# A change to a kernel

A Trainium2 kernel in raw Bass. Each change is traced through the code before it is run; then its result is given, and at the end why.

## The inputs

From the reference program:

~~~python
kernel_name = 'mk_conv_seq_d4_conv_nchw256_r4_bf6723'
~~~

The reference program's inputs, by name, type and shape:

~~~text
x: float32 [16, 64, 32, 32]
L0_conv_w_qkv: float32 [768, 64]
L0_conv_w_proj: float32 [64, 256]
L0_conv_b_proj: float32 [64]
L0_conv_g1: float32 [64]
L0_conv_beta1: float32 [64]
L0_conv_g2: float32 [64]
L0_conv_beta2: float32 [64]
L0_conv_w1: float32 [256, 64]
L0_conv_b1: float32 [256]
L0_conv_w2: float32 [64, 256]
L0_conv_b2: float32 [64]
L1_conv_w1: float32 [64, 64, 3, 3]
L1_conv_g1: float32 [64]
L1_conv_b1: float32 [64]
L1_conv_m1: float32 [64]
L1_conv_v1: float32 [64]
L1_conv_w2: float32 [64, 64, 3, 3]
L1_conv_g2: float32 [64]
L1_conv_b2: float32 [64]
L1_conv_m2: float32 [64]
L1_conv_v2: float32 [64]
L2_conv_weight: float32 [1, 64, 1, 1]
L2_conv_bias: float32 [1, 64, 1, 1]
L3_conv_ln_w: float32 [64]
L3_conv_ln_b: float32 [64]
L3_conv_W_in: float32 [256, 64]
L3_conv_conv_w: float32 [128, 4]
L3_conv_conv_b: float32 [128]
L3_conv_W_x: float32 [36, 128]
L3_conv_W_dt: float32 [128, 4]
L3_conv_b_dt: float32 [128]
L3_conv_A_log: float32 [128, 16]
L3_conv_Dp: float32 [128]
L3_conv_W_out: float32 [64, 128]
~~~

## The kernel

This version passes the check below. Parts that the changes do not touch are left out, as marked.

~~~python
from contextlib import ExitStack
import concourse.bass as bass
from concourse import mybir
ALU = mybir.AluOpType
ACT = mybir.ActivationFunctionType
F32 = mybir.dt.float32
BF16 = mybir.dt.bfloat16
AX_X = mybir.AxisListType.X
P = 128
NB, C, IMG = 16, 64, 32
S = IMG * IMG
HALF = S // 2
PAIRS = NB // 2
EPS = 1e-5
DMA = 16
# ... lines 16 to 24 left out
def layer_norm_phase(nc, sem, x_d, gain, shift, mean_m, out_d):
    with ExitStack() as ctx:
        sb = lambda name, shape, dt=F32: ctx.enter_context(nc.sbuf_tensor(name, shape, dt))
# ... lines 28 to 31 left out
        xn = sb("ln_xn", [P, FLIGHT, S])
# ... lines 33 to 36 left out
        consts_in, eps_set, mean_done, xc_done, sq_done, var_done, ln_done, rstd_done, xhat_done, xn_done, xn_free = (
            sem(f"ln_{n}") for n in ("consts_in", "eps_set", "mean_done", "xc_done", "sq_done", "var_done",
                                     "ln_done", "rstd_done", "xhat_done", "xn_done", "xn_free"))
        x_in = [sem(f"ln_x_in{n}") for n in range(FLIGHT // 2)]
        stored = [sem(f"ln_stored{n}") for n in range(FLIGHT // 2)]
# ... lines 42 to 46 left out
        def _(sp):
            def load(i, u):
                sp.wait_ge(xc_done, FLIGHT * i + u + 1)
                sp.dma_start(x[:, u, :], xv[bass.ds(FLIGHT * i + u, 1)].rearrange("a p s -> (a p) s")).then_inc(x_in[u // 2], DMA)
# ... lines 51 to 117 left out
def attention_phase(nc, sem, xn_d, wqkvT, ident_bf, attn_d):
# ... lines 119 to 136 left out
        found, at = [], 0
# ... lines 138 to 157 left out
        same = [u for u in UNITS[stage] if (u[1] == "max") == is_max]
# ... lines 159 to 162 left out
        at = UNITS[stage].index(unit)
# ... lines 164 to 170 left out
    with ExitStack() as ctx:
        sb = lambda name, shape, dt=F32: ctx.enter_context(nc.sbuf_tensor(name, shape, dt))
        ps = lambda name, shape: ctx.enter_context(nc.psum_tensor(name, shape, F32))
        xn = sb("at_xn", [P, S])
        w = sb("at_w", [P, 3 * INNER])
        ident = sb("at_ident", [P, P], BF16)
# ... lines 177 to 181 left out
        KH = sb("at_KH", [P, 2, S], BF16)
# ... lines 183 to 200 left out
        def hs(h):
            return slice(h * HALF, (h + 1) * HALF)
# ... lines 203 to 219 left out
        def _(sp):
# ... lines 221 to 223 left out
            def load_x(b):
                for rows in (slice(0, C), slice(C, P)):
                    sp.dma_start(xn[rows, :], xn_d[bass.ds(b, 1)].rearrange("a c s -> (a c) s")).then_inc(xn_in, DMA)
# ... lines 227 to 381 left out
        def _(act):
# ... lines 383 to 389 left out
            def period(grp, par, stage):
                for s in range(STEPS):
                    half, kb = divmod(s, KB)
                    if stage != "lead":
# ... lines 394 to 397 left out
                        for pair in range(2):
                            act.wait_ge(sc_ready, 2 * (STEPS * grp + s) + pair + 1)
                            two = slice(2 * pair, 2 * pair + 2)
# ... lines 401 to 494 left out
def feed_forward_conv_phase(nc, sem, attn_d, x_d, wpT, b_proj, g2, beta2, w1T, b1, w2T, b2, mean_m,
# ... lines 496 to 498 left out
    M = FF // P
    PADDED = IMG + 2
    KH = 3
    with ExitStack() as ctx:
        sb = lambda name, shape, dt=F32: ctx.enter_context(nc.sbuf_tensor(name, shape, dt))
# ... lines 504 to 507 left out
        cw = sb("fc_cw", [P, 2, 2 * KH, C])
        cols = sb("fc_cols", [P, 12])
# ... lines 510 to 524 left out
        res = sb("fc_res", [P, 2, S])
# ... lines 526 to 531 left out
            sem(f"fc_{n}") for n in ("cleared", "eps_set", "first_in", "consts_in", "vectors_in", "bn_ln", "bn_inv", "bn_tmp", "bn_done", "proj_done", "y_done",
                                     "mean_done", "yc_done", "sq_done", "var_done", "ln_done", "rstd_done", "xhat_done",
                                     "yn_done", "ff1_done", "relu_done", "ff2_done", "y2_done", "pad1_first", "pad1_second",
                                     "conv1_done", "c1_done", "pad2_second",
                                     "conv2_done", "res_done", "out_done", "out_free", "total_done"))
        in_sem = [sem(f"fc_in{u}") for u in range(2)]
        stored = [sem(f"fc_stored{u}") for u in range(2)]
# ... lines 539 to 544 left out
        def hs(h):
            return slice(h * HALF, (h + 1) * HALF)
# ... lines 547 to 563 left out
        def _(sp):
            sp.dma_start(wp[:], wpT.rearrange("(g p) c -> p g c", p=P)).then_inc(first_in, DMA)
            sp.dma_start(mm[:], mean_m).then_inc(first_in, DMA)
            def load(i, u):
                sp.wait_ge(y_done, 2 * i + u + 1)
                sp.wait_ge(proj_done, 2 * i + u + 1)
                for b in range(2):
                    for g in range(GROUPS):
                        sp.dma_start(att[:, u, b, g, :], av[bass.ds(2 * i + u, 1), b, g].rearrange("a q s -> (a q) s"))\
                            .then_inc(in_sem[u], DMA)
                sp.dma_start(x[:, u, :], xv[bass.ds(2 * i + u, 1)].rearrange("a p s -> (a p) s")).then_inc(in_sem[u], DMA)
# ... lines 575 to 587 left out
        def _(pe):
# ... lines 589 to 594 left out
            def conv(dst, src, n, u, h):
                for t in range(2 * KH):
                    y0, x0 = h * IMG // 2 + t % KH, 2 * (t // KH)
                    for b in range(2):
                        m = nc.tensor.matmul(dst[u][rows(b), hs(h)], cw[:, n, t, :],
                                             src[:, u, b, y0:y0 + IMG // 2, x0:x0 + IMG],
                                             start=(t == 0), stop=(t == 2 * KH - 1))
                return m
# ... lines 603 to 662 left out
        def _(act):
# ... lines 664 to 675 left out
            def deviations_and_hidden(i, u):
# ... lines 677 to 680 left out
                for t in range(2 * M):
                    act.wait_ge(ff1_done, (2 * i + u) * 2 * M + t + 1)
                    nc.scalar.activation(hid[:, u, t // M, t % M, :], (B, A)[t % 2][u][:], ACT.Relu,
                                         bias=b1c[:, t % M:t % M + 1]).then_inc(relu_done, 1)
# ... lines 685 to 714 left out
        def _(dve):
# ... lines 716 to 719 left out
            for n in range(2):
                nc.vector.memset(cw[C:P, n, KH:, :], 0.0).then_inc(cleared, 1)
            nc.vector.memset(total[:], 0.0).then_inc(total_done, 2)
            for n in range(2):
                dve.wait_ge(bn_inv, n + 1)
                k = 4 * n
                nc.vector.tensor_tensor(bn[:, k + 1:k + 2], bn[:, k + 1:k + 2], cols[:, k + 4:k + 5], ALU.mult).then_inc(bn_tmp, 1)
                dve.wait_ge(bn_tmp, 2 * n + 1)
                nc.vector.tensor_tensor(bn[:, k + 3:k + 4], bn[:, k + 1:k + 2], cols[:, k + 6:k + 7], ALU.mult).then_inc(bn_tmp, 1)
                dve.wait_ge(bn_tmp, 2 * n + 2)
                nc.vector.tensor_tensor(bn[:, k + 2:k + 3], cols[:, k + 5:k + 6], bn[:, k + 3:k + 4],
                                        ALU.subtract).then_inc(bn_done, 1)
            dve.wait_ge(bn_done, 2)
            def add_x(i, u):
                dve.wait_ge(proj_done, 2 * i + u + 3)
                nc.vector.scalar_tensor_tensor(out=y[:, u, :], in0=A[u][:], scalar=cols[:, 0:1], in1=x[:, u, :],
                                               op0=ALU.add, op1=ALU.add).then_inc(y_done, 1)
            def centre(i, u):
                dve.wait_ge(mean_done, 2 * i + u + 1)
                nc.vector.tensor_tensor(yc[:, u, :], y[:, u, :], B[u][:], ALU.subtract).then_inc(yc_done, 1)
            def scale(i, u):
                dve.wait_ge(rstd_done, 2 * i + u + 1)
                nc.vector.tensor_tensor(yn[:, u, :], yc[:, u, :], rstd[:, u, :], ALU.mult).then_inc(xhat_done, 1)
                dve.wait_ge(xhat_done, 2 * i + u + 1)
                nc.vector.tensor_scalar(yn[:, u, :], yn[:, u, :], cols[:, 1:2], cols[:, 2:3], ALU.mult, ALU.add)\
                    .then_inc(yn_done, 1)
            def add_y(i, u):
                dve.wait_ge(ff2_done, 2 * i + u + 1)
                nc.vector.scalar_tensor_tensor(out=y2[:, u, :], in0=B[u][:], scalar=cols[:, 3:4],
                                               in1=y[:, u, :], op0=ALU.add, op1=ALU.add).then_inc(y2_done, 1)
# ... lines 750 to 758 left out
            def a_pass(back, front):
# ... lines 760 to 769 left out
                nc.vector.scalar_tensor_tensor(out=res[:, u, :], in0=B[u][:], scalar=bn[:, 5:6],
                                               in1=y2[:, u, :], op0=ALU.mult, op1=ALU.add).then_inc(res_done, 1)
# ... lines 772 to 775 left out
                nc.vector.tensor_tensor(total[:], total[:], acc[:, u:u + 1], ALU.add).then_inc(total_done, 1)
# ... lines 777 to 780 left out
        def _(pool):
            pool.sem_inc(out_free, 2)
            for n, v in enumerate(vectors):
                pool.dma_start(cols[:, n:n + 1], for_both_images(v)).then_inc(vectors_in, DMA)
            for m in range(M):
                pool.dma_start(b1c[:, m:m + 1], b1[m * P:(m + 1) * P].rearrange("(p o) -> p o", o=1)).then_inc(vectors_in, DMA)
            for pad in (pad1, pad2):
                nc.gpsimd.memset(pad[:], 0.0).then_inc(cleared, 1)
            with pool.Fori(0, ROUNDS) as i:
                for u in range(2):
                    pool.wait_ge(out_done, 2 * i + u + 1)
                    pool.dma_start(ov[bass.ds(2 * i + u, 1)].rearrange("a p s -> (a p) s"), out[:, u, :]).then_inc(stored[u], DMA)
                    pool.wait_ge(stored[u], (i + 1) * DMA)
                    pool.sem_inc(out_free, 1)
def whitening_phase(nc, sem, x_d, total, pair_m, mask_m, ident_m, centred, wm):
    NC, ITERATIONS = 16, 5
    ROUNDS = PAIRS // 2
    with ExitStack() as ctx:
        sb = lambda name, shape, dt=F32: ctx.enter_context(nc.sbuf_tensor(name, shape, dt))
        pm = sb("wh_pair", [P, P])
        mask = sb("wh_mask", [P, P])
        ident = sb("wh_ident", [P, P])
# ... lines 803 to 812 left out
        diag = sb("wh_diag", [P, P])
# ... lines 814 to 817 left out
        consts_in, mean_sum, mean_done, xc_done, kept, turned_done, xt_done, gram_part, gram_done, pe_step, dve_step, act_step = (
            sem(f"wh_{n}") for n in ("consts_in", "mean_sum", "mean_done", "xc_done", "kept", "turned_done",
                                     "xt_done", "gram_part", "gram_done", "pe_step", "dve_step", "act_step"))
# ... lines 821 to 824 left out
        def _(sp):
            sp.dma_start(pm[:], pair_m).then_inc(consts_in, DMA)
            sp.dma_start(mask[:], mask_m).then_inc(consts_in, DMA)
            sp.dma_start(ident[:], ident_m).then_inc(consts_in, DMA)
# ... lines 829 to 833 left out
        def _(pe):
            pe.wait_ge(consts_in, 3 * DMA)
            nc.tensor.matmul(small[:, 0:1], pm[:], total[:], start=True, stop=True).then_inc(mean_sum, 1)
            pe.sem_inc(turned_done, 2)
            with pe.Fori(0, ROUNDS) as i:
                for u in range(2):
                    pe.wait_ge(xc_done, 2 * i + u + 3)
                    pe.wait_ge(xt_done, 2 * i + u + 1)
                    for k in range(S // P):
                        m = nc.tensor.transpose(turned[u][:, k * P:(k + 1) * P], xc[:, u, k * P:(k + 1) * P], ident[:])
# ... lines 844 to 863 left out
        def _(act):
            nc.scalar.preload_act_table_set("natural_log_exp_and_others")
            act.sem_inc(xt_done, 2)
            act.sem_inc(kept, 2)
            with act.Fori(0, ROUNDS) as i:
                for u in range(2):
                    act.wait_ge(xc_done, 2 * i + u + 3)
                    nc.scalar.activation(centred[:, bass.ds(2 * i + u, 1), :].rearrange("p a s -> p (a s)"), xc[:, u, :],
                                         ACT.Copy).then_inc(kept, 1)
                    act.wait_ge(turned_done, 2 * i + u + 3)
                    act.wait_ge(gram_done, 2 * i + u + 1)
                    nc.scalar.activation(xt[:, u, :], turned[u][:], ACT.Copy).then_inc(xt_done, 1)
# ... lines 876 to 880 left out
        def _(dve):
            nc.vector.memset(gram[:], 0.0).then_inc(gram_done, 2)
            dve.wait_ge(mean_sum, 1)
            nc.vector.tensor_scalar(mean[:], small[:, 0:1], 1.0 / (NB * S), None, ALU.mult).then_inc(mean_done, 1)
            dve.wait_ge(mean_done, 1)
            dve.sem_inc(xc_done, 2)
            with dve.Fori(0, ROUNDS) as i:
                for u in range(2):
# ... lines 889 to 891 left out
                    nc.vector.tensor_scalar(xc[:, u, :], x[:, u, :], mean[:, 0:1], None, ALU.subtract).then_inc(xc_done, 1)
                for u in range(2):
                    dve.wait_ge(gram_part, 2 * i + u + 1)
                    dve.wait_ge(gram_done, 2 * i + u + 2)
                    nc.vector.tensor_tensor(gram[:], gram[:], product[u][:], ALU.add).then_inc(gram_done, 1)
            dve.wait_ge(gram_done, PAIRS + 2)
            nc.vector.tensor_tensor(gram[:], gram[:], mask[:], ALU.mult).then_inc(dve_step, 1)
# ... lines 899 to 901 left out
            nc.vector.scalar_tensor_tensor(out=sigma[:], in0=small[:], scalar=1.0 / (NB * S), in1=mask[:],
                                           op0=ALU.mult, op1=ALU.mult).then_inc(dve_step, 1)
            dve.wait_ge(dve_step, 3)
            nc.vector.scalar_tensor_tensor(out=sigma[:], in0=ident[:], scalar=EPS, in1=sigma[:],
                                           op0=ALU.mult, op1=ALU.add).then_inc(dve_step, 1)
            dve.wait_ge(dve_step, 4)
            nc.vector.tensor_tensor(diag[:], sigma[:], ident[:], ALU.mult).then_inc(dve_step, 1)
            dve.wait_ge(dve_step, 5)
            nc.vector.tensor_reduce(col[:, 0:1], diag[:], AX_X, ALU.add).then_inc(dve_step, 1)
# ... lines 911 to 913 left out
            nc.vector.tensor_scalar(sn[:], sigma[:], col[:, 1:2], None, ALU.mult).then_inc(dve_step, 1)
            nc.vector.tensor_copy(pw[0][:], ident[:]).then_inc(dve_step, 1)
            for n in range(ITERATIONS):
# ... lines 917 to 920 left out
                nc.vector.tensor_scalar(half_q[:], small[:], 0.5, None, ALU.mult).then_inc(dve_step, 1)
                dve.wait_ge(dve_step, 12 + 4 * n)
                nc.vector.scalar_tensor_tensor(out=pw[0][:], in0=pw[0][:], scalar=1.5, in1=half_q[:],
                                               op0=ALU.mult, op1=ALU.subtract).then_inc(dve_step, 1)
            dve.wait_ge(dve_step, 9 + 4 * ITERATIONS)
            dve.wait_ge(act_step, 2)
            nc.vector.tensor_scalar(wm[:], pw[0][:], col[:, 3:4], None, ALU.mult).then_inc(dve_step, 1)
            dve.wait_ge(dve_step, 10 + 4 * ITERATIONS)
def whiten_norm_phase(nc, sem, x, wm, weight, bias, ln_w, ln_b, mean_m, xw_d, xn_d):
    ROUNDS = PAIRS // FLIGHT
    with ExitStack() as ctx:
        sb = lambda name, shape, dt=F32: ctx.enter_context(nc.sbuf_tensor(name, shape, dt))
        xw = sb("wn_xw", [P, FLIGHT, S])
# ... lines 934 to 936 left out
        xn = sb("wn_xn", [P, FLIGHT, S])
        mm = sb("wn_mean_m", [P, P])
        cols = sb("wn_cols", [P, 4])
# ... lines 940 to 945 left out
        stored = [sem(f"wn_stored{n}") for n in range(FLIGHT // 2)]
# ... lines 947 to 950 left out
        def _(sp):
            for n, v in enumerate((weight, bias, ln_w, ln_b)):
                sp.dma_start(cols[:, n:n + 1], for_both_images(v)).then_inc(consts_in, DMA)
            sp.dma_start(mm[:], mean_m).then_inc(consts_in, DMA)
            for dst in (xw_d, xn_d):
                sp.dma_start(dst[NB], x[0:C, 0, :]).then_inc(filled, DMA)
            sp.wait_ge(filled, 2 * DMA)
        @block.tensor
        def _(pe):
            pe.wait_ge(consts_in, 5 * DMA)
            with pe.Fori(0, ROUNDS) as i:
                for n, (src, done) in enumerate(((x, white_done), (xw, mean_done), (sq, var_done))):
                    for u in range(FLIGHT):
# ... lines 964 to 970 left out
                        for h in range(2):
                            hs = slice(h * HALF, (h + 1) * HALF)
                            m = nc.tensor.matmul(bank[u][:, hs], (wm if n == 0 else mm)[:], moving[:, hs], start=True, stop=True)
                        m.then_inc(done, 1)
        @block.scalar
        def _(act):
            nc.scalar.preload_act_table_set("natural_log_exp_and_others")
            act.wait_ge(eps_set, 1)
            act.sem_inc(ln_done, FLIGHT)
            with act.Fori(0, ROUNDS) as i:
# ... lines 981 to 983 left out
                for u in range(FLIGHT):
                    act.wait_ge(var_done, FLIGHT * i + u + 1)
                    nc.scalar.activation(rstd[:, u, :], bank[u][:], ACT.Ln, bias=eps[:]).then_inc(ln_done, 1)
# ... lines 987 to 989 left out
        def _(dve):
            nc.vector.memset(eps[:], EPS).then_inc(eps_set, 1)
            dve.wait_ge(consts_in, 5 * DMA)
            with dve.Fori(0, ROUNDS) as i:
                for u in range(FLIGHT):
                    dve.wait_ge(white_done, FLIGHT * i + u + 1)
                    dve.wait_ge(free, FLIGHT * i + u + 1)
                    nc.vector.tensor_scalar(xw[:, u, :], bank[u][:], cols[:, 0:1], cols[:, 1:2], ALU.mult, ALU.add)\
                        .then_inc(xw_done, 1)
                for u in range(FLIGHT):
                    dve.wait_ge(mean_done, FLIGHT * i + u + 1)
                    nc.vector.tensor_tensor(xc[:, u, :], xw[:, u, :], bank[u][:], ALU.subtract).then_inc(xc_done, 1)
                for u in range(FLIGHT):
                    dve.wait_ge(rstd_done, FLIGHT * i + u + 1)
                    nc.vector.tensor_tensor(xn[:, u, :], xc[:, u, :], rstd[:, u, :], ALU.mult).then_inc(xhat_done, 1)
                    dve.wait_ge(xhat_done, FLIGHT * i + u + 1)
                    nc.vector.tensor_scalar(xn[:, u, :], xn[:, u, :], cols[:, 2:3], cols[:, 3:4], ALU.mult, ALU.add)\
                        .then_inc(xn_done, 1)
        @block.gpsimd
        def _(pool):
            pool.sem_inc(free, FLIGHT)
            with pool.Fori(0, ROUNDS) as i:
                for u in range(FLIGHT):
                    pool.wait_ge(xn_done, FLIGHT * i + u + 1)
                    for dst, src in ((xw_d, xw), (xn_d, xn)):
                        pool.dma_start(view(dst)[bass.ds(FLIGHT * i + u, 1)].rearrange("a p s -> (a p) s"), src[:, u, :])\
                            .then_inc(stored[u // 2], DMA)
                    if u % 2:
                        pool.wait_ge(stored[u // 2], 4 * (i + 1) * DMA)
                        pool.sem_inc(free, 2)
def state_space_phase(nc, sem, xn_d, xw_d, w_inT, conv_w, conv_b, w_xT, w_dtT, b_dt, a_log, d_p, w_outT,
                      select_m, ident_m, rows_d, out_d):
    DI, KC = conv_w.shape
    N = a_log.shape[1]
    R = w_dtT.shape[0]
    assert DI == P and 2 * N == 32
    DEPTH = 4
    SLOTS = 8
    B_LEAD = 6
    assert N % DEPTH == 0 and N % SLOTS == 0
    with ExitStack() as ctx:
        sb = lambda name, shape, dt=F32: ctx.enter_context(nc.sbuf_tensor(name, shape, dt))
        ps = lambda name: ctx.enter_context(nc.psum_tensor(name, [P, S], F32))
        w_in = sb("ss_w_in", [P, 2 * DI])
        cw = sb("ss_cw", [P, KC])
        cols = sb("ss_cols", [P, 3])
        w_x = sb("ss_w_x", [P, 2 * N + R])
        w_dt = sb("ss_w_dt", [P, DI])
        a_neg = sb("ss_a", [P, N])
# ... lines 1039 to 1048 stand in the diff
        bc_rest = sb("ss_bc_rest", [2 * N, S])
        bc_mid = sb("ss_bc_mid", [2 * N, S], BF16)
        dt = sb("ss_dt", [P, S])
        soft = [sb(f"ss_soft{n}", [P, S]) for n in range(2)]
        lin = sb("ss_lin", [P, S])
        delta = sb("ss_delta", [P, 2, S])
        du = sb("ss_du", [P, 2, S])
        brow = sb("ss_brow", [N, 2, S])
        bsb = sb("ss_bsb", [P, SLOTS, S])
# ... lines 1058 to 1073 stand in the diff
        def hs(h):
            return slice(h * HALF, (h + 1) * HALF)
        TURN = 3
        LEAD = DEPTH - 2
        AT_X, AT_CONV, AT_Z, AT_BC, AT_REST, AT_MID, AT_DT, AT_LOW, AT_DELTA = 3, 4, 8, 9, 10, 11, 12, 12, 13
        def loop_steps(b, par):
            return [(b, par, n) for n in range(TURN, N)] + [(b + 1, 1 - par, n) for n in range(TURN)]
        def ahead(b, par, n, k):
            return (b, par, n + k) if n + k < N else (b + 1, 1 - par, n + k - N)
        @block.sync
        def _(sp):
            def load(dst, src, b, done):
# ... lines 1086 to 1093 stand in the diff
            sp.dma_start(w_x[:, 0:2 * N], w_xT[:, R:]).then_inc(consts_in, DMA)
            sp.dma_start(w_x[:, 2 * N:], w_xT[:, 0:R]).then_inc(consts_in, DMA)
            sp.dma_start(w_dt[2 * N:2 * N + R, :], w_dtT).then_inc(consts_in, DMA)
            sp.dma_start(a_neg[:], a_log).then_inc(consts_in, DMA)
            sp.dma_start(w_out[:], w_outT).then_inc(consts_in, DMA)
            sp.dma_start(select[:], select_m).then_inc(consts_in, DMA)
            sp.dma_start(ident[:], ident_m).then_inc(consts_in, DMA)
            def store(b):
                sp.wait_ge(res_done, b + 2)
                sp.dma_start(out_d[bass.ds(b, 1)].rearrange("a c s -> (a c) s"), res[:]).then_inc(stored, DMA)
            def write_rows(b, par):
                sp.wait_ge(brow_done, b + 1)
                sp.dma_start(rows_d[par], brow[:, par, :]).then_inc(rows_out, DMA)
            def spread_b(b, par, n):
                if n == 0:
                    sp.wait_ge(rows_out, (b + 2) * DMA)
                if isinstance(b, int) and b == 0:
                    if n >= SLOTS:
                        sp.wait_ge(drive_done, n - SLOTS + 1 + DEPTH)
                else:
                    sp.wait_ge(drive_done, b * N + n - SLOTS + 1 + DEPTH)
                sp.dma_start(bsb[:, n % SLOTS, :], rows_d[par, n:n + 1, :].broadcast_to([P, S])).then_inc(b_in[n % SLOTS], DMA)
            def step(b, par, n):
                if n == AT_REST:
                    write_rows(b + 1, 1 - par)
# ... lines 1119 to 1125 stand in the diff
            load(xw[:, 0, :], xw_d, 0, xw_in)
            write_rows(0, 0)
            for n in range(B_LEAD):
                spread_b(0, 0, n)
            for n in range(TURN):
                step(0, 0, n)
            with sp.Fori(0, NB // 2) as j:
                for g in range(2):
                    for now in loop_steps(2 * j + g, g):
                        step(*now)
                    between(2 * j + g, g)
            sp.wait_ge(stored, (NB + 1) * DMA)
            sp.wait_ge(xw_in, (NB + 1) * DMA)
            sp.wait_ge(rows_out, (NB + 2) * DMA)
            for b_slot in b_in:
# ... lines 1141 to 1159 stand in the diff
                    for h in range(2):
                        m = nc.tensor.matmul(aux[0:2 * N + R, hs(h)], w_x[:], u_in[:, par, hs(h)], start=True, stop=True)
                else:
                    pe.wait_ge(dt_done, b + 1)
                    pe.wait_ge(brow_done, b + 1)
                    rows = slice(2 * N, 2 * N + R)
                    for h in range(2):
                        m = nc.tensor.matmul(aux[:, hs(h)], w_dt[rows, :], dt[rows, hs(h)], start=True, stop=True)
                m.then_inc(aux_ready, 1)
            pe.sem_inc(y_ready, DEPTH)
            def spread(dst, first, b, par, n):
                for h in range(2):
                    m = nc.tensor.matmul(dst[:, hs(h)], select[:, first + n, :], bc[0:3 * 2 * N, par, hs(h)],
                                         start=True, stop=True)
                return m
# ... lines 1175 to 1183 stand in the diff
                    pe.wait_ge(low_done, b + 1)
                pe.wait_ge(seen_done, b * N + n + 1)
                spread(Cp, N, b, par, n).then_inc(c_ready, 1)
# ... lines 1187 to 1196 stand in the diff
                if n:
                    add_state(0, 0, n - 1)
            with pe.Fori(0, NB // 2) as j:
                for g in range(2):
                    b = 2 * j + g
                    before = (b, g, TURN - 1)
                    for now in loop_steps(b, g):
                        step(*now)
# ... lines 1205 to 1229 stand in the diff
                act.wait_ge(rows_out, b * DMA)
                nc.scalar.activation(brow[:, par, :], aux[0:N, :], ACT.Copy).then_inc(brow_done, 1)
            def middles(b, par):
                act.wait_ge(rest_done, b + 1)
                nc.scalar.activation(bc_mid[:], bc_rest[:], ACT.Copy).then_inc(mid_done, 1)
                nc.scalar.activation(bc[2 * N:4 * N, par, :], bc_rest[:], ACT.Copy).then_inc(mid_done, 1)
            def softplus(b):
# ... lines 1237 to 1259 stand in the diff
                for h in range(2):
                    if not (isinstance(b, int) and b == 0 and n == 0):
                        if h == 0:
                            act.wait_ge(first_half_done, b * N + n)
                        else:
                            act.wait_ge(state_done, b * N + n + DEPTH)
                    nc.scalar.activation(decay[:, hs(h)], delta[:, par, hs(h)], ACT.Exp, scale=a_neg[:, n:n + 1])\
# ... lines 1267 to 1278 stand in the diff
                    middles(b + 1, 1 - par)
                if n == AT_DT:
                    softplus(b + 1)
            make_decay(0, 0, 0)
            for n in range(TURN):
                step(0, 0, n)
            with act.Fori(0, NB // 2) as j:
                for g in range(2):
                    for now in loop_steps(2 * j + g, g):
# ... lines 1288 to 1335 stand in the diff
                dve.wait_ge(decay_done, 2 * (b * N + n) + 1)
                nc.vector.tensor_tensor_scan(now[:, hs(0)], decay[:, hs(0)], drive[:, n % DEPTH, hs(0)], 0.0,
                                             ALU.mult, ALU.add).then_inc(first_half_done, 1)
                dve.wait_ge(first_half_done, b * N + n + 1)
                dve.wait_ge(decay_done, 2 * (b * N + n) + 2)
                nc.vector.tensor_tensor_scan(now[:, hs(1)], decay[:, hs(1)], drive[:, n % DEPTH, hs(1)], now[:, HALF - 1:HALF],
                                             ALU.mult, ALU.add).then_inc(state_done, 1)
            def see(b, par, n):
                dve.wait_ge(state_done, b * N + n + 1 + DEPTH)
                dve.wait_ge(c_ready, b * N + n + 1)
                dve.wait_ge(y_ready, b * N + n + 1)
                nc.vector.tensor_tensor(seen[:, n % DEPTH, :], state[:, n % 2, :], Cp[:], ALU.mult).then_inc(seen_done, 1)
# ... lines 1348 to 1374 stand in the diff
            with dve.Fori(0, NB // 2) as j:
                for g in range(2):
                    b = 2 * j + g
                    for now in loop_steps(b, g):
                        scan(*now)
                        see(*now)
                        if now[2] < TURN:
                            finish(b, g, now[2])
                        else:
                            prepare(b + 1, 1 - g, now[2])
        @block.gpsimd
        def _(pool):
            pool.sem_inc(drive_done, DEPTH)
            def make_drive(b, par, n):
                if n == 0:
                    pool.wait_ge(du_done, b + 1)
# ... lines 1391 to 1402 stand in the diff
            for n in range(TURN):
                step(0, 0, n)
            with pool.Fori(0, NB // 2) as j:
                for g in range(2):
# ... lines 1407 to 1412 stand in the diff
    with ExitStack() as ctx:
        def sem(name):
            return ctx.enter_context(nc.semaphore(name))
        def scratch(name, shape):
            return nc.dram_tensor(name, shape, F32, kind="Internal").ap()
        xn_d = scratch("scratch_xn", [NB, C, S])
        attn_d = scratch("scratch_attn", [NB, INNER, S])
        x2_d = scratch("scratch_x2", [NB, C, S])
        xw_d = scratch("scratch_xw", [NB + 1, C, S])
        xm_d = scratch("scratch_xm", [NB + 1, C, S])
# ... lines 1423 to 1426 left out
        layer_norm_phase(nc, sem, x, a["L0_conv_g1"], a["L0_conv_beta1"], a["mean_m"], xn_d)
        attention_phase(nc, sem, xn_d, a["L0_conv_w_qkv"], a["ident_bf"], attn_d)
# ... lines 1429 to 1432 left out
        with nc.sbuf_tensor("x_centred", [P, PAIRS, S], F32) as centred:
            whitening_phase(nc, sem, x2_d, total, a["pair_m"], a["mask_m"], a["ident"], centred, wm)
            whiten_norm_phase(nc, sem, centred, wm, a["L2_conv_weight"], a["L2_conv_bias"], a["L3_conv_ln_w"],
                              a["L3_conv_ln_b"], a["mean_m"], xw_d, xm_d)
        state_space_phase(nc, sem, xm_d, xw_d, a["L3_conv_W_in"], a["L3_conv_conv_w"], a["L3_conv_conv_b"],
                          a["L3_conv_W_x"], a["L3_conv_W_dt"], a["L3_conv_b_dt"], a["L3_conv_A_log"], a["L3_conv_Dp"],
                          a["L3_conv_W_out"], a["select_m"], a["ident"], rows_d, out.rearrange("n c h w -> n c (h w)"))
def kernel(**inputs):
# ... lines 1441 to 1448 left out
    for name in ("L1_conv_w1", "L1_conv_w2"):
        arrays[name] = arrays[name].transpose(1, 2, 3, 0).reshape(C, 9, C)
    for name in ("L2_conv_weight", "L2_conv_bias"):
        arrays[name] = arrays[name].reshape(C)
    eye = np.eye(P, dtype=np.float32)
    arrays["ident"] = eye
    arrays["ident_bf"] = eye.astype(ml_dtypes.bfloat16)
    arrays["mean_m"] = np.kron(np.eye(2), np.full((C, C), 1.0 / C)).astype(np.float32)
    arrays["pair_m"] = np.kron(np.ones((2, 2)), np.eye(C)).astype(np.float32)
# ... lines 1458 to 1465 left out
    out = nc.dram_tensor("out", (NB, C, IMG, IMG), F32, kind="ExternalOutput").ap()
# ... lines 1467 to 1469 left out
~~~

## The check

Each version is built for the chip and then run in the instruction-level simulator with its race detector on. The run must end, and the outputs must be finite and agree with the reference within bounds. A version can fail by a data race, a semaphore race, a deadlock, NaN or inf, wrong values, a read of memory that it has not written, or a refusal by the build. The simulator fills memory that was never written with NaN and refuses most reads of bytes that still belong to an earlier tile.

## Change 1, to the kernel above

~~~diff
--- before.py
+++ after.py
@@ -1039,10 +1039,12 @@
         w_out = sb("ss_w_out", [P, C])
         select = sb("ss_select", [3 * 2 * N, 2 * N, P], BF16)
         ident = sb("ss_ident", [P, P])
-        xn = sb("ss_xn", [P, S])
+        w_taps = sb("ss_w_taps", [P, 2, DI])
+        w_plain = sb("ss_w_plain", [P, C])
+        diag = sb("ss_diag", [P, KC + 1, P])
+        xn = sb("ss_xn", [P, S + KC - 1])
         xw = sb("ss_xw", [C, 2, S])
-        xpad = sb("ss_xpad", [P, KC - 1 + S])
-        cv = [sb(f"ss_cv{n}", [P, S]) for n in range(2)]
+        pre = sb("ss_pre", [P, S])
         u_in = sb("ss_u_in", [P, 2, S])
         gate = sb("ss_gate", [P, 2, S])
         bc = sb("ss_bc", [P, 2, S], BF16)
@@ -1058,16 +1060,17 @@
         drive = sb("ss_drive", [P, DEPTH, S])
         state = sb("ss_state", [P, 2, S])
         seen = sb("ss_seen", [P, DEPTH, S])
-        yv = [sb(f"ss_yv{n}", [P, S]) for n in range(2)]
+        yv = sb("ss_yv", [P, S])
         res = sb("ss_res", [C, S])
         aux, decay, Cp, Y = ps("ss_aux"), ps("ss_decay"), ps("ss_C"), ps("ss_Y")
-        (cleared, consts_in, a_exp, a_set, xn_in, xw_in, aux_ready, xpad_done, conv_step, u_done, gate_done, hi_done, rest_done,
-         mid_done, low_done, abs_done, exp_done, soft_done, lin_done, delta_done, du_done, brow_done, rows_out, c_ready,
+        (cleared, consts_in, a_exp, a_set, xn_in, xw_in, aux_ready, pre_done, plain_ready, plain_done, diag_done, taps_ready, taps_done, u_done, w_in_done, gate_done, hi_done, rest_done,
+         mid_done, low_done, abs_done, exp_done, soft_done, relu_done, delta_done, du_done, brow_done, rows_out, c_ready,
          first_half_done, decay_done, drive_done, state_done, seen_done, y_ready, y_step, out_ready, res_done, stored, dt_done) = (
             sem(f"ss_{n}") for n in (
-                "cleared", "consts_in", "a_exp", "a_set", "xn_in", "xw_in", "aux_ready", "xpad_done", "conv_step", "u_done",
+                "cleared", "consts_in", "a_exp", "a_set", "xn_in", "xw_in", "aux_ready", "pre_done", "plain_ready", "plain_done", "diag_done", "taps_ready", "taps_done",
+                "u_done", "w_in_done",
                 "gate_done", "hi_done", "rest_done", "mid_done", "low_done", "abs_done", "exp_done", "soft_done",
-                "lin_done", "delta_done", "du_done", "brow_done", "rows_out", "c_ready", "first_half_done", "decay_done", "drive_done",
+                "relu_done", "delta_done", "du_done", "brow_done", "rows_out", "c_ready", "first_half_done", "decay_done", "drive_done",
                 "state_done", "seen_done", "y_ready", "y_step", "out_ready", "res_done", "stored", "dt_done"))
         b_in = [sem(f"ss_b_in{n}") for n in range(SLOTS)]
         block = ctx.enter_context(nc.Block())
@@ -1086,8 +1089,12 @@
                 sp.dma_start(dst, src[bass.ds(b, 1)].rearrange("a c s -> (a c) s")).then_inc(done, DMA)
             sp.sem_inc(stored, DMA)
             sp.sem_inc(rows_out, DMA)
-            sp.dma_start(w_in[0:C, :], w_inT).then_inc(xn_in, DMA)
-            load(xn[0:C, :], xn_d, 0, xn_in)
+            def load_x(b):
+                load(xn[0:C, KC - 1:], xn_d, b, xn_in)
+                load(xn[C:P, KC - 2:KC - 2 + S], xn_d, b, xn_in)
+            sp.dma_start(w_in[0:C, :], w_inT).then_inc(w_in_done, DMA)
+            sp.wait_ge(cleared, 1)
+            load_x(0)
             sp.dma_start(cw[:], conv_w).then_inc(consts_in, DMA)
             for n, v in enumerate((conv_b, b_dt, d_p)):
                 sp.dma_start(cols[:, n:n + 1], v.rearrange("(c o) -> c o", o=1)).then_inc(consts_in, DMA)
@@ -1119,7 +1126,7 @@
                 spread_b(*ahead(b, par, n, B_LEAD))
                 if n == TURN:
                     sp.wait_ge(gate_done, b + 1)
-                    load(xn[0:C, :], xn_d, b + 1, xn_in)
+                    load_x(b + 1)
             def between(b, par):
                 store(b)
                 load(xw[:, 1 - par, :], xw_d, b + 1, xw_in)
@@ -1141,19 +1148,30 @@
                 sp.wait_ge(b_slot, 2 * NB * DMA)
         @block.tensor
         def _(pe):
-            pe.wait_ge(cleared, 3)
+            pe.wait_ge(consts_in, 11 * DMA)
+            pe.wait_ge(w_in_done, DMA)
+            nc.tensor.matmul(aux[:, 0:C], w_in[0:C, 0:DI], ident[0:C, 0:C], start=True, stop=True).then_inc(plain_ready, 1)
+            pe.wait_ge(plain_done, 1)
+            pe.wait_ge(diag_done, KC + 1)
+            for k in range(KC):
+                m = nc.tensor.matmul(Cp[0:C, k * DI:(k + 1) * DI], w_plain[:], diag[:, k, :], start=True, stop=True)
+            m.then_inc(taps_ready, 1)
+            pe.wait_ge(taps_done, 2)
             def unit(b, par, k):
                 if k == 0:
-                    pe.wait_ge(xn_in, (b + 2) * DMA)
+                    pe.wait_ge(xn_in, (b + 1) * 2 * DMA)
                     if not isinstance(b, int):
                         pe.wait_ge(res_done, b)
-                        pe.wait_ge(lin_done, b)
+                        pe.wait_ge(relu_done, b)
                     for h in range(2):
-                        m = nc.tensor.matmul(aux[:, hs(h)], w_in[:, 0:DI], xn[:, hs(h)], start=True, stop=True)
+                        for k in range(KC // 2):
+                            m = nc.tensor.matmul(aux[:, hs(h)], w_taps[:, k, :], xn[:, h * HALF + 2 * k:(h + 1) * HALF + 2 * k],
+                                                 start=(k == 0), stop=(k == KC // 2 - 1))
                 elif k == 1:
-                    pe.wait_ge(xpad_done, b + 1)
+                    pe.wait_ge(pre_done, b + 1)
                     for h in range(2):
-                        m = nc.tensor.matmul(aux[:, hs(h)], w_in[:, DI:2 * DI], xn[:, hs(h)], start=True, stop=True)
+                        m = nc.tensor.matmul(aux[:, hs(h)], w_in[0:C, DI:2 * DI], xn[0:C, KC - 1 + h * HALF:KC - 1 + (h + 1) * HALF],
+                                             start=True, stop=True)
                 elif k == 2:
                     pe.wait_ge(gate_done, b + 1)
                     pe.wait_ge(u_done, b + 1)
@@ -1175,9 +1193,11 @@
             def add_state(b, par, n):
                 pe.wait_ge(seen_done, b * N + n + 2)
                 if n == 0:
-                    pe.wait_ge(y_step, 2 * b + 1)
+                    pe.wait_ge(y_step, b + 1)
+                    for h in range(2):
+                        nc.tensor.matmul(Y[:, hs(h)], diag[:, KC, :], u_in[:, par, hs(h)], start=True, stop=False)
                 for h in range(2):
-                    m = nc.tensor.matmul(Y[:, hs(h)], ident[:], seen[:, n % DEPTH, hs(h)], start=(n == 0), stop=(n == N - 1))
+                    m = nc.tensor.matmul(Y[:, hs(h)], ident[:], seen[:, n % DEPTH, hs(h)], start=False, stop=(n == N - 1))
                 m.then_inc(y_ready, 1)
             def step(b, par, n):
                 if n == 0:
@@ -1187,10 +1207,7 @@
                 for at, k in ((AT_X, 0), (AT_Z, 1), (AT_BC, 2), (AT_DT, 3)):
                     if n == at:
                         unit(b + 1, 1 - par, k)
-            for k in range(2):
-                unit(0, 0, k)
-            pe.wait_ge(consts_in, 11 * DMA)
-            for k in range(2, 4):
+            for k in range(4):
                 unit(0, 0, k)
             for n in range(TURN):
                 step(0, 0, n)
@@ -1205,25 +1222,27 @@
                         add_state(*before)
                         before = now
                         if now[2] == 1:
-                            pe.wait_ge(y_step, 2 * b + 3)
-                            pe.wait_ge(lin_done, b + 2)
+                            pe.wait_ge(y_step, b + 2)
+                            pe.wait_ge(relu_done, b + 2)
+                            pe.wait_ge(xw_in, (b + 1) * DMA)
                             for h in range(2):
-                                m = nc.tensor.matmul(aux[0:C, hs(h)], w_out[:], yv[1][:, hs(h)], start=True, stop=True)
+                                nc.tensor.matmul(aux[0:C, hs(h)], w_out[:], yv[:, hs(h)], start=True, stop=False)
+                                m = nc.tensor.matmul(aux[0:C, hs(h)], ident[0:C, 0:C], xw[:, g, hs(h)], start=False, stop=True)
                             m.then_inc(out_ready, 1)
         @block.scalar
         def _(act):
             def take_x(b):
                 act.wait_ge(aux_ready, 4 * b + 1)
-                act.wait_ge(conv_step, KC * b + 1)
-                nc.scalar.activation(xpad[:, KC - 1:], aux[:], ACT.Copy).then_inc(xpad_done, 1)
+                nc.scalar.activation(pre[:], aux[:], ACT.Identity, bias=cols[:, 0:1]).then_inc(pre_done, 1)
             def gates(b, par):
                 act.wait_ge(aux_ready, 4 * b + 2)
                 nc.scalar.activation(gate[:, par, :], aux[:], ACT.Silu).then_inc(gate_done, 1)
-                act.wait_ge(conv_step, KC * (b + 1) + 1)
-                nc.scalar.activation(u_in[:, par, :], cv[1][:], ACT.Silu).then_inc(u_done, 1)
+                act.wait_ge(pre_done, b + 1)
+                nc.scalar.activation(u_in[:, par, :], pre[:], ACT.Silu).then_inc(u_done, 1)
                 nc.scalar.preload_act_table_set("natural_log_exp_and_others")
-            def take_dt(b):
+            def take_dt(b, par):
                 act.wait_ge(aux_ready, 4 * b + 3)
+                nc.scalar.activation(bc[0:2 * N, par, :], aux[0:2 * N, :], ACT.Copy).then_inc(hi_done, 1)
                 nc.scalar.activation(dt[2 * N:2 * N + R, :], aux[2 * N:2 * N + R, :], ACT.Copy).then_inc(dt_done, 1)
             def take_b(b, par):
                 act.wait_ge(rest_done, b + 1)
@@ -1237,23 +1256,33 @@
                 act.wait_ge(aux_ready, 4 * b + 4)
                 if not isinstance(b, int):
                     act.wait_ge(delta_done, b)
-                nc.scalar.activation(lin[:], aux[:], ACT.Identity, bias=cols[:, 1:2]).then_inc(lin_done, 1)
-                act.wait_ge(lin_done, b + 1)
-                nc.scalar.activation(soft[0][:], lin[:], ACT.Abs).then_inc(abs_done, 1)
+                nc.scalar.activation(soft[0][:], aux[:], ACT.Abs, bias=cols[:, 1:2]).then_inc(abs_done, 1)
+                nc.scalar.activation(lin[:], aux[:], ACT.Relu, bias=cols[:, 1:2]).then_inc(relu_done, 1)
                 act.wait_ge(abs_done, b + 1)
                 nc.scalar.activation(soft[0][:], soft[0][:], ACT.Exp, scale=-1.0).then_inc(exp_done, 1)
                 act.wait_ge(exp_done, b + 1)
                 nc.scalar.activation(soft[1][:], soft[0][:], ACT.Ln, bias=1.0).then_inc(soft_done, 1)
+            act.wait_ge(plain_ready, 1)
+            nc.scalar.activation(w_plain[:], aux[:, 0:C], ACT.Copy).then_inc(plain_done, 1)
+            act.wait_ge(taps_ready, 1)
+            for n in range(2):
+                nc.scalar.activation(w_taps[n * C:(n + 1) * C, :, :],
+                                     Cp[0:C, 0:KC * DI].rearrange("c (k two d) -> c two k d", two=2, d=DI)[:, n, :, :], ACT.Copy)\
+                    .then_inc(taps_done, 1)
+            act.wait_ge(consts_in, 11 * DMA)
             take_x(0)
             gates(0, 0)
-            act.wait_ge(consts_in, 11 * DMA)
             nc.scalar.activation(a_neg[:], a_neg[:], ACT.Exp).then_inc(a_exp, 1)
-            take_dt(0)
+            take_dt(0, 0)
             act.wait_ge(rest_done, 1)
             nc.scalar.activation(brow[:, 0, :], aux[0:N, :], ACT.Copy).then_inc(brow_done, 1)
             middles(0, 0)
             softplus(0)
             act.wait_ge(a_set, 1)
+            def take_out(b):
+                act.wait_ge(out_ready, b + 1)
+                act.wait_ge(stored, (b + 1) * DMA)
+                nc.scalar.activation(res[:], aux[0:C, :], ACT.Copy).then_inc(res_done, 1)
             def make_decay(b, par, n):
                 if n == 0:
                     act.wait_ge(delta_done, b + 1)
@@ -1267,12 +1296,14 @@
                         .then_inc(decay_done, 1)
             def step(b, par, n):
                 make_decay(*ahead(b, par, n, 1))
+                if n == 2 and not isinstance(b, int):
+                    take_out(b - 1)
                 if n == AT_X:
                     take_x(b + 1)
                 if n == AT_Z:
                     gates(b + 1, 1 - par)
                 if n == AT_BC:
-                    take_dt(b + 1)
+                    take_dt(b + 1, 1 - par)
                 if n == AT_REST:
                     take_b(b + 1, 1 - par)
                 if n == AT_MID:
@@ -1288,48 +1319,21 @@
                         step(*now)
         @block.vector
         def _(dve):
-            nc.vector.memset(w_in[C:P, :], 0.0).then_inc(cleared, 1)
-            nc.vector.memset(xn[C:P, :], 0.0).then_inc(cleared, 1)
-            nc.vector.memset(xpad[:, 0:KC - 1], 0.0).then_inc(cleared, 1)
+            nc.vector.memset(xn[:], 0.0).then_inc(cleared, 1)
             dve.wait_ge(consts_in, 11 * DMA)
             dve.sem_inc(y_step, 1)
             dve.sem_inc(state_done, DEPTH)
             dve.sem_inc(seen_done, 1)
             dve.sem_inc(res_done, 1)
-            dve.sem_inc(conv_step, 1)
-            def conv(b, k):
-                dve.wait_ge(conv_step, KC * b + k + 1)
-                if k == 0:
-                    dve.wait_ge(xpad_done, b + 1)
-                    if not isinstance(b, int):
-                        dve.wait_ge(u_done, b)
-                    nc.vector.tensor_scalar(cv[0][:], xpad[:, 0:S], cw[:, 0:1], cols[:, 0:1], ALU.mult, ALU.add)\
-                        .then_inc(conv_step, 1)
-                else:
-                    nc.vector.scalar_tensor_tensor(out=cv[k % 2][:], in0=xpad[:, k:k + S], scalar=cw[:, k:k + 1],
-                                                   in1=cv[1 - k % 2][:], op0=ALU.mult, op1=ALU.add).then_inc(conv_step, 1)
-            def high(b, par):
-                dve.wait_ge(aux_ready, 4 * b + 3)
-                nc.vector.tensor_copy(bc[0:2 * N, par, :], aux[0:2 * N, :]).then_inc(hi_done, 1)
+            for k in range(KC + 1):
+                nc.vector.tensor_scalar(diag[:, k, :], ident[:], cw[:, k:k + 1] if k < KC else cols[:, 2:3], None, ALU.mult)\
+                    .then_inc(diag_done, 1)
             def take_rest(b, par):
                 dve.wait_ge(hi_done, b + 1)
                 nc.vector.tensor_tensor(bc_rest[:], aux[0:2 * N, :], bc[0:2 * N, par, :], ALU.subtract).then_inc(rest_done, 1)
-            def low(b, par):
-                dve.wait_ge(mid_done, 2 * b + 2)
-                nc.vector.tensor_tensor(bc[4 * N:6 * N, par, :], bc_rest[:], bc_mid[:], ALU.subtract).then_inc(low_done, 1)
-            def steps_of(b, par):
-                dve.wait_ge(soft_done, b + 1)
-                nc.vector.scalar_tensor_tensor(out=delta[:, par, :], in0=lin[:], scalar=0.0, in1=soft[1][:],
-                                               op0=ALU.max, op1=ALU.add).then_inc(delta_done, 1)
-                dve.wait_ge(delta_done, b + 1)
-            for k in range(KC):
-                conv(0, k)
             dve.wait_ge(a_exp, 1)
             nc.vector.tensor_scalar(a_neg[:], a_neg[:], -1.0, None, ALU.mult).then_inc(a_set, 1)
-            high(0, 0)
             take_rest(0, 0)
-            low(0, 0)
-            steps_of(0, 0)
             def scan(b, par, n):
                 dve.wait_ge(drive_done, b * N + n + 1 + DEPTH)
                 now = state[:, n % 2, :]
@@ -1348,27 +1352,10 @@
             def finish(b, par, n):
                 if n == 0:
                     dve.wait_ge(y_ready, (b + 1) * N + DEPTH)
-                    nc.vector.scalar_tensor_tensor(out=yv[0][:], in0=u_in[:, par, :], scalar=cols[:, 2:3], in1=Y[:],
-                                                   op0=ALU.mult, op1=ALU.add).then_inc(y_step, 1)
-                    dve.wait_ge(y_step, 2 * b + 2)
-                    nc.vector.tensor_tensor(yv[1][:], yv[0][:], gate[:, par, :], ALU.mult).then_inc(y_step, 1)
-                if n == 2:
-                    dve.wait_ge(out_ready, b + 1)
-                    dve.wait_ge(stored, (b + 1) * DMA)
-                    dve.wait_ge(xw_in, (b + 1) * DMA)
-                    nc.vector.tensor_tensor(res[:], xw[:, par, :], aux[0:C, :], ALU.add).then_inc(res_done, 1)
+                    nc.vector.tensor_tensor(yv[:], gate[:, par, :], Y[:], ALU.mult).then_inc(y_step, 1)
             def prepare(b, par, n):
-                for k in range(KC):
-                    if n == AT_CONV + k:
-                        conv(b, k)
-                if n == AT_BC:
-                    high(b, par)
                 if n == AT_REST:
                     take_rest(b, par)
-                if n == AT_LOW:
-                    low(b, par)
-                if n == AT_DELTA:
-                    steps_of(b, par)
             for n in range(TURN):
                 scan(0, 0, n)
                 see(0, 0, n)
@@ -1391,12 +1378,20 @@
                 pool.wait_ge(b_in[n % SLOTS], (N // SLOTS * b + n // SLOTS + 1) * DMA)
                 pool.wait_ge(state_done, b * N + n + 1)
                 nc.gpsimd.tensor_tensor(drive[:, n % DEPTH, :], du[:, par, :], bsb[:, n % SLOTS, :], ALU.mult).then_inc(drive_done, 1)
+            def low(b, par):
+                pool.wait_ge(mid_done, 2 * b + 2)
+                nc.gpsimd.tensor_tensor(bc[4 * N:6 * N, par, :], bc_rest[:], bc_mid[:], ALU.subtract).then_inc(low_done, 1)
+                pool.wait_ge(low_done, b + 1)
             def make_du(b, par):
+                pool.wait_ge(soft_done, b + 1)
+                pool.wait_ge(relu_done, b + 1)
+                nc.gpsimd.tensor_tensor(delta[:, par, :], lin[:], soft[1][:], ALU.add).then_inc(delta_done, 1)
                 pool.wait_ge(delta_done, b + 1)
                 pool.wait_ge(u_done, b + 1)
                 nc.gpsimd.tensor_tensor(du[:, par, :], delta[:, par, :], u_in[:, par, :], ALU.mult).then_inc(du_done, 1)
             def step(b, par, n):
                 make_drive(*ahead(b, par, n, LEAD))
+            low(0, 0)
             make_du(0, 0)
             for n in range(LEAD):
                 make_drive(0, 0, n)
@@ -1407,6 +1402,9 @@
                     b = 2 * j + g
                     for now in loop_steps(b, g):
                         step(*now)
+                        if now[2] == AT_LOW:
+                            pool.wait_ge(drive_done, b * N + AT_LOW + LEAD + 1 + DEPTH)
+                            low(b + 1, 1 - g)
                         if now[2] == AT_DELTA:
                             make_du(b + 1, 1 - g)
 def conv_transformer_ssm(nc, a, out):
~~~

### Trace

1. Hunks, in order.
- Allocation: adds `w_taps`, `w_plain`, `diag`, `pre`; `xn` grows to S+KC-1; `xpad`, `cv` go.
- `yv` becomes one tile; new semaphores; `lin_done` becomes `relu_done`; `conv_step` goes.
- SP: `load_x` writes two shifted copies of `xn` after `cleared`; `w_in` signals `w_in_done`.
- PE: prologue into `aux[:, 0:C]` and `Cp`; units 0 and 1 rewritten; the D term opens the `Y` group; `xw` joins the output group.
- ACT: `pre`; hi copy in `take_dt`; Abs/Relu from `aux`; prologue copies; `take_out`.
- DVE: one memset, `diag`; `conv`, `high`, `low`, `steps_of` go; `finish` shrinks.
- Pool: `low`, and `delta` inside `make_du`.

2. Shapes. `2 * N == 32` gives N=16, DI=128. The old `xpad_done`/`cv[1]` read after k=KC-1 makes KC even; KC=4 is taken. `Cp[0:C, 0:KC*DI]` is then 512 columns, one bank, each matmul with `start=True` and no accumulation, so cleared bits do no harm. Space: removed `xpad`, two `cv`, one `yv` (about 16 KiB); added 4096+1024+256+2560+12 bytes, a net shrink.

3. Convolution values. `w_plain[d,c] = w_in[c,d]`; `Cp[c, k*128+d] = w_in[c,d]*cw[d,k]`. The rearrange `(k two d)` puts tap 2k+n in `w_taps[n*C:, k]`. For k=0, column t of the top half holds x[t-3] (tap 0), the bottom half, loaded at column 2, holds x[t-2] (tap 1). For k=1, column t+2 gives x[t-1] and x[t]. That equals the old `xpad[:, k:k+S]` = x[t+k-3]. Largest column read is 1025 of 1027. Pad columns stay zero from the memset, ordered by `sp.wait_ge(cleared, 1)`. Unit 1 reads columns 3.., which is x[t].

4. Prologue order. Chain: `plain_ready` → copy → `plain_done`, `diag_done` 5 → `taps_ready` → two copies → `taps_done` 2 → unit 0 overwrites `aux`. `diag` follows `consts_in` on DVE. `consts_in` counts cw 1, cols 3, then 7: 11. PE's wait on it does not block SP, whose `cleared` wait is met by DVE's first instruction. Both `w_taps` copies only read `Cp` on one engine. The n=1 copy reads PSUM partitions 0-63 and writes 64-127; the passing `middles` shifts partitions on ACT too, and the Trainium skill does not say more on it.

5. `xn_in`: two DMAs per image; b=0 waits 32, b=1 waits 64, b=16 waits 544; loads run for 0..16. `load_x(b+1)` waits `gate_done` b+1, so no later pair is in flight when a wait is met, and unit(b,0), unit(b,1) have finished reading. Only full totals are awaited.

6. `aux` readers, hi and dt. ACT issues the hi copy (partitions 0-31) then the dt copy (partitions 32..32+R). DVE `take_rest` waits `hi_done` and reads `aux[0:32]` while ACT may read the dt rows. The Trainium skill, "PSUM — Partial Sum Buffer", states that collisions go by bank × quadrant and that different quadrants of one bank run clean. Rows 0-31 and 32+ are separate quadrants. `take_b` reads `aux[0:N]` after `rest_done`. Unit 3 waits `dt_done` and `brow_done`, which lie behind `rest_done` and `hi_done`. All readers are covered.

7. Does unit 0 overwrite `aux` under the Abs read? It waits `relu_done` b; Abs is issued before Relu on ACT, and no PE line waits `abs_done` directly. Another chain: unit(b,0) sits in step(b-1,3), after PE's `seen_done` wait for image b-1... For b=1: step(0,3) waits `seen_done` 4, see(0,2) follows scan(0,2), which waits `decay_done`; make_decay(0,0,0) waits `delta_done` 1, behind `soft_done`, `exp_done`, `abs_done` 1. The output matmul of image b waits `relu_done` b+2; Abs(b+1) is ordered by step(b+1,1)'s `seen_done` wait, which needs see(b+1,0), decay(b+1,0), `delta_done` b+2. That chain closes it. Unit(b+1,0) follows the same way.

8. `res_done`. Initial 1; take_out(j) makes it j+2. Unit(b+1,0) waits b+1, i.e. take_out(b-1), the last output written to `aux` before step(b,3). In ACT's loop `step(b+1, ., 2)` calls take_out(b), b from 0 to 15; `b` is symbolic there, and int in the prologue, which skips it. `store(b)` waits b+2. Counts agree. Cycle test: take_out(b) needs `out_ready`, which needs finish(b,0), after see(b+1,0), needing decay(b+1,0), already issued. ACT's make_decay(b+1,3), issued just before, waits on scans of (b+1,2), which need no `res_done`. No cycle.

9. `y_step`. Initial 1, finish(b) makes b+2. add_state(b,0) waits b+1, finish(b-1); the output waits b+2. The `Y` group opens with `start=True` per bank. add_state(16,0) opens a group never stopped; the old code also opened it with `start=(n == 0)`, and nothing reads it. finish(b+1) rewriting `yv` waits `y_ready` of matmuls issued after the output matmul; the Trainium skill, "TensorE: Matmul & The Clock Gate", states matmuls complete in program order. `u_in[par]` for the D term: unit(b,2) waited `u_done` b+1. Its rewrite in gates(b+2) follows `aux_ready` 4(b+2)+2, later on PE.

10. `xw`. PE waits `xw_in` b+1. `between(b)` loads slot 1-par after `store(b)` waits `res_done` b+2, after output b, hence after output b-1 read that slot. Load b+2 is issued only after output b+1 passed its wait, so no increments mix.

11. Removed `u_done` b wait: does take_x(b+1) rewrite `pre` under the Silu of gates(b)? It waits `aux_ready` 4(b+1)+1, after unit(b,2), which waited `u_done` b+1. Ordered. Hi write `bc[0:32, par]` for image b+1: `aux_ready` lies behind all spreads of image b-1 on PE.

12. Pool `low`. Inputs `bc_rest`, `bc_mid` are SBUF on partitions 0-31; output on 64-95. The Trainium skill, "GPSIMD Engine Reference", states each core works on its native 16 partitions for `tensor_tensor`, and gives a quadrant-based extended reach; whether the builder accepts an output starting at 64 for inputs at 0 it does not say. This stays open. Counts: `drive_done` at now=(b,12): drives made number b·16+12+2+1, plus DEPTH 4, exactly the wait. `low_done` wait fences the next instruction. take_rest(b+2) rewriting `bc_rest` follows `hi_done`, behind PE's `low_done` wait at step(b+1,0). middles(b+2) follows `rest_done`.

13. `delta`, `lin`. relu(v)+ln(1+exp(-|v|)) equals the old form. softplus(b+1) waits `delta_done` b+1 before rewriting `lin` and `soft`; for b=0, `delta_done`... the call softplus(1) in the prologue does not occur since AT_DT=12 ≥ TURN, so it is symbolic. Writing `delta[1-g]` for b+1 at (b,13): its readers on ACT, decays of b-1, precede `soft_done` on ACT; completion is carried by Pool's `state_done` waits for (b,·) scans, which follow `decay_done`. `du` rewrite versus drives of b-1: the `drive_done` wait at AT_LOW covers them. Delta(b+1) is needed by ACT at step(b,15); Pool reaches it after drive(b,15), needing `state_done` for (b,11). No cycle.

14. Weighing. Counts, shifts and chains all close on printed lines; fp32 reassociation should stay within bounds. The riskiest new access is the Pool `low` with its partition shift 0→64, a possible refusal that no printed line settles; next is the Abs read of `aux`, closed by `act.wait_ge(delta_done, b + 1)` in make_decay through `seen_done`. The forecast is a pass.

Verdict before the run: it passes the check (chance of passing: 62 in 100).

### Result

The version passed the check. It also gave the right result on a Trainium2 chip.

## Why change 1 passed

A near version failed with a data race:

~~~text
RaceCondition: Serialization hazard (Pool instruction with Q7 core 0 writing SBUF partitions 64-79 then Pool instruction with Q7 core 4 writing SBUF partitions 64-79): the earlier instruction is Pool instruction #310 and engine Pool is only synchronized with Pool instructions through #309 when the current instruction issues; two Q7 cores both reading, or both writing, the same 16 SBUF partitions at the same time can corrupt data and hang the Pool engine (seen on trn2 hardware). Make the Pool engine wait for the earlier instruction's completion before it issues the current one.
Earlier instruction:
[cut]
~~~

From that version to this one:

~~~diff
--- before.py
+++ after.py
@@ -1382,4 +1382,5 @@
                 pool.wait_ge(mid_done, 2 * b + 2)
                 nc.gpsimd.tensor_tensor(bc[4 * N:6 * N, par, :], bc_rest[:], bc_mid[:], ALU.subtract).then_inc(low_done, 1)
+                pool.wait_ge(low_done, b + 1)
             def make_du(b, par):
                 pool.wait_ge(soft_done, b + 1)
@@ -1403,4 +1404,5 @@
                         step(*now)
                         if now[2] == AT_LOW:
+                            pool.wait_ge(drive_done, b * N + AT_LOW + LEAD + 1 + DEPTH)
                             low(b + 1, 1 - g)
                         if now[2] == AT_DELTA:
~~~

The weakest place is `low`, moved from DVE to Pool. It reads `bc_rest` and `bc_mid` on partitions 0-31 and writes `bc[4 * N:6 * N, par, :]`, partitions 64-95 for N=16. Its Pool neighbours, `make_drive` and `make_du`, write all 128 partitions.

The message states the rule: two Q7 cores must not both write, or both read, the same 16 partitions at once; it speaks of partitions, not of tensors. It names core 0 writing partitions 64-79, then core 4 writing them. The first is likely `low`, the second likely the `delta` add in the prologue's `make_du(0, 0)`, which without a fence waits only on `soft_done` and `relu_done`. `pool.wait_ge(low_done, b + 1)` closes that order. On trn2 this has been seen to corrupt data and hang the engine, as the message says; the near version was not run on a chip.

The reverse order, a drive still in flight when `low` issues in the loop, is closed by the `drive_done` wait: 16b+15 drives plus DEPTH 4 is 16b+19, every drive issued so far. Removing that wait alone was not run.

The Trainium skill, "GPSIMD Engine Reference", states that consecutive Pool instructions are no barrier between cores. The kernel before the change ran `low` on DVE, so no printed Pool compute line shifted partitions. The chip run was also right.

The trace in hindsight. Step 12 decided it: it recounted the `drive_done` wait and saw that `low_done` fences the next instruction, but framed the risk as a refusal and never named the cross-core hazard. Its premise that each core works on its native 16 partitions is false: the cores are counted from the operand's start partition, so core 0 writes 64-79 in `low`. The result settles that doubt: the shifted `low` builds and runs, as does step 4's shifted copy.

Step 2, "a net shrink": removed 4108+8192+4096 = 16396 bytes; added 4096+1024+256+2560+12 = 7948; that holds. The claim in step 10, "Load b+2 is issued only after output b+1 passed its wait", holds too: `between(b+1)` issues load b+2 after `store(b+1)` has waited for `res_done` b+3. Step 2 took KC=4 as a guess, though the copy of `KC // 2` taps into `w_taps`, of shape `[P, 2, DI]`, fixes it; step 7 partly on `see` and `scan` lines split by the diff.

To carry over. When an op moves onto GpSimd and its output (or an input) starts on another partition than a neighbour's output (or input) while both cover some of the same 16 partitions, check that a wait or an explicit drain on Pool makes the earlier one complete before the later one issues, even when the neighbours touch different tensors.
